# Attention tail and normalisation work moved off the vector engine: tail values folded into the residual input on the scalar and gpsimd engines, and row and query normalisation redistributed

A Trainium2 kernel in raw Bass, reviewed for correctness before it was run.

## The reference

~~~python
import numpy as np
import jax
import jax.numpy as jnp
def _softmax(x, axis=-1):
    return jax.nn.softmax(x, axis=axis)
def _gelu(x):
    return jax.nn.gelu(x, approximate=True)
def _silu(x):
    return jax.nn.silu(x)
def _sigmoid(x):
    return jax.nn.sigmoid(x)
def _layernorm(x, axis=-1, eps=1e-05):
    m = jnp.mean(x, axis=axis, keepdims=True)
    v = jnp.var(x, axis=axis, keepdims=True)
    return (x - m) / jnp.sqrt(v + eps)
def _scatter_add(tgt, idx, src, axis=0):
    return tgt.at[idx].add(src)
def _segment_sum(src, seg, n):
    return jax.ops.segment_sum(src, seg, n)
kernel_name = 'mk_xattn_ffn_d1_seqx_r2_2a6144'
def setup_inputs(seed: int=0):
    np.random.seed(seed)
    _w = jnp.asarray
    def _rec_inputs():
        import jax
        import jax.numpy as jnp
        _rk = jax.random.key(seed)
        x = 0.0002417 + 0.9998 * jax.random.normal(jax.random.fold_in(_rk, 1), (1, 4096, 512), jnp.float32)
        _lenS = 4096 - jax.random.randint(jax.random.fold_in(_rk, 7), (1,), 0, max(1, 4096 // 4) + 1, jnp.int32)
        _lenS2 = 3202 - jax.random.randint(jax.random.fold_in(_rk, 8), (1,), 0, max(1, 3202 // 4) + 1, jnp.int32)
        _ctx_1024P = jax.random.normal(jax.random.fold_in(_rk, 11), (1, 16, 512), jnp.float32)
        _ctx_1024c = jax.random.dirichlet(jax.random.fold_in(_rk, 511), 0.3 * jnp.ones((16,), jnp.float32), (1, 3202))
        _ctx_1024t = jnp.einsum('bsk,bkd->bsd', _ctx_1024c, _ctx_1024P)
        _ctx_1024t = _ctx_1024t * jax.lax.rsqrt(jnp.mean(jnp.square(_ctx_1024t)) + 1e-12) * 0.953939
        ctx_1024 = 7.22013e-05 + 1.00017 * (_ctx_1024t + 0.3 * jax.random.normal(jax.random.fold_in(_rk, 611), (1, 3202, 512), jnp.float32))
        return (x, ctx_1024)
    x, ctx_1024 = _rec_inputs()
    def _L0_xattn_setup():
        import jax, jax.numpy as jnp
        import numpy as np
        D_MODEL = 512
        B, S = (4, 1024)
        key = jax.random.key(seed)
        ks = jax.random.split(key, 10)
        s = 1.0 / np.sqrt(D_MODEL)
        return {'k': jax.random.normal(ks[0], (B, S, D_MODEL), jnp.float32), 'v': jax.random.normal(ks[1], (B, S, D_MODEL), jnp.float32), 'q': jax.random.normal(ks[2], (B, S, D_MODEL), jnp.float32), 'Wk': jax.random.normal(ks[3], (D_MODEL, D_MODEL), jnp.float32) * s, 'Wv': jax.random.normal(ks[4], (D_MODEL, D_MODEL), jnp.float32) * s, 'bv': jnp.zeros((D_MODEL,), jnp.float32), 'Wq': jax.random.normal(ks[5], (D_MODEL, D_MODEL), jnp.float32) * s, 'bq': jnp.zeros((D_MODEL,), jnp.float32), 'Wo': jax.random.normal(ks[6], (D_MODEL, D_MODEL), jnp.float32) * s, 'bo': jnp.zeros((D_MODEL,), jnp.float32)}
    _L0_xattn_all = _L0_xattn_setup()
    _L0_xattn_in = {k: v for k, v in _L0_xattn_all.items() if k in ('Wk', 'Wv', 'bv', 'Wq', 'bq', 'Wo', 'bo')}
    del _L0_xattn_all
    def _L0_ffn_setup():
        import jax, jax.numpy as jnp
        import numpy as np
        E = 16
        K = 2
        LOAD = 1.0
        def _dispatch(xb, pb, cap):
            T, C = xb.shape
            top_k_probs, ei = jax.lax.top_k(pb, K)
            flat = ei.swapaxes(0, 1).ravel()
            one_hot = jax.nn.one_hot(flat, E, dtype=jnp.int32)
            pos = jnp.cumsum(one_hot, axis=0) * one_hot
            pos = pos.reshape(K, T, E).swapaxes(0, 1)
            pos = jnp.max(pos, axis=-1) - 1
            ei2 = flat.reshape(K, T).swapaxes(0, 1)
            xr = jnp.repeat(xb, K, axis=0)
            buf = jnp.zeros((E, cap, C), xb.dtype)
            buf = buf.at[ei2.ravel(), pos.ravel()].set(xr, mode='drop')
            return (top_k_probs, pos, ei2, buf)
        def _collect(eo_b, ei_b, pos_b, tk_b):
            out = eo_b[ei_b, pos_b]
            return jnp.sum(tk_b[..., None] * out, axis=1)
        key = jax.random.key(seed)
        k1, k2, k3, k4, k5 = jax.random.split(key, 5)
        B, T, C, H = (8, 2048, 512, 256)
        n_layer = 12
        x = jax.random.normal(k1, (B, T, C), dtype=jnp.float32)
        w_router = jax.random.normal(k2, (C, E), dtype=jnp.float32) * 0.02
        w_fc = jax.random.normal(k3, (E, C, H), dtype=jnp.float32) * 0.02
        w_gate = jax.random.normal(k4, (E, C, H), dtype=jnp.float32) * 0.02
        w_proj = jax.random.normal(k5, (E, H, C), dtype=jnp.float32) * (0.02 * (2 * n_layer) ** (-0.5))
        return {'x': x, 'w_router': w_router, 'w_fc': w_fc, 'w_gate': w_gate, 'w_proj': w_proj}
    _L0_ffn_all = _L0_ffn_setup()
    _L0_ffn_in = {k: v for k, v in _L0_ffn_all.items() if k in ('w_router', 'w_fc', 'w_gate', 'w_proj')}
    del _L0_ffn_all
    return {'x': x, 'ctx_1024': ctx_1024, 'L0_xattn_Wk': _L0_xattn_in['Wk'], 'L0_xattn_Wv': _L0_xattn_in['Wv'], 'L0_xattn_bv': _L0_xattn_in['bv'], 'L0_xattn_Wq': _L0_xattn_in['Wq'], 'L0_xattn_bq': _L0_xattn_in['bq'], 'L0_xattn_Wo': _L0_xattn_in['Wo'], 'L0_xattn_bo': _L0_xattn_in['bo'], 'L0_ffn_w_router': _L0_ffn_in['w_router'], 'L0_ffn_w_fc': _L0_ffn_in['w_fc'], 'L0_ffn_w_gate': _L0_ffn_in['w_gate'], 'L0_ffn_w_proj': _L0_ffn_in['w_proj']}
def reference(x, ctx_1024, L0_xattn_Wk, L0_xattn_Wv, L0_xattn_bv, L0_xattn_Wq, L0_xattn_bq, L0_xattn_Wo, L0_xattn_bo, L0_ffn_w_router, L0_ffn_w_fc, L0_ffn_w_gate, L0_ffn_w_proj):
    import jax
    import jax.numpy as jnp
    def _L0_xattn_ref(k, v, q, Wk, Wv, bv, Wq, bq, Wo, bo):
        import jax, jax.numpy as jnp
        import numpy as np
        D_MODEL = 512
        B, S = (4, 1024)
        kp = jnp.einsum('bsd,ed->bse', k, Wk)
        vp = jnp.einsum('bsd,ed->bse', v, Wv) + bv
        qp = jnp.einsum('bsd,ed->bse', q, Wq) + bq
        scale = 1.0 / jnp.sqrt(jnp.float32(kp.shape[-1]))
        scores = jnp.einsum('bqd,bkd->bqk', qp, kp) * scale
        probs = jax.nn.softmax(scores, axis=-1)
        ctx = jnp.einsum('bqk,bkd->bqd', probs, vp)
        return jnp.einsum('bqd,ed->bqe', ctx, Wo) + bo
    def _L0_ffn_ref(x, w_router, w_fc, w_gate, w_proj):
        import jax, jax.numpy as jnp
        import numpy as np
        E = 16
        K = 2
        LOAD = 1.0
        def _dispatch(xb, pb, cap):
            T, C = xb.shape
            top_k_probs, ei = jax.lax.top_k(pb, K)
            flat = ei.swapaxes(0, 1).ravel()
            one_hot = jax.nn.one_hot(flat, E, dtype=jnp.int32)
            pos = jnp.cumsum(one_hot, axis=0) * one_hot
            pos = pos.reshape(K, T, E).swapaxes(0, 1)
            pos = jnp.max(pos, axis=-1) - 1
            ei2 = flat.reshape(K, T).swapaxes(0, 1)
            xr = jnp.repeat(xb, K, axis=0)
            buf = jnp.zeros((E, cap, C), xb.dtype)
            buf = buf.at[ei2.ravel(), pos.ravel()].set(xr, mode='drop')
            return (top_k_probs, pos, ei2, buf)
        def _collect(eo_b, ei_b, pos_b, tk_b):
            out = eo_b[ei_b, pos_b]
            return jnp.sum(tk_b[..., None] * out, axis=1)
        B, T, C = x.shape
        cap = int(LOAD * K * max(1, T / E))
        g = jnp.einsum('btc,ce->bte', x, w_router)
        gate_probs = jax.nn.softmax(g, axis=-1)
        top_k_probs, positions, indices, expert_inputs = jax.vmap(lambda xb, pb: _dispatch(xb, pb, cap))(x, gate_probs)
        expert_inputs = jnp.swapaxes(expert_inputs, 0, 1).reshape(E, B * cap, C)
        gg = jnp.einsum('enc,ech->enh', expert_inputs, w_gate)
        h = jnp.einsum('enc,ech->enh', expert_inputs, w_fc)
        h = jax.nn.silu(gg) * h
        o = jnp.einsum('enh,ehc->enc', h, w_proj)
        expert_outputs = jnp.swapaxes(o.reshape(E, B, cap, C), 0, 1)
        y = jax.vmap(_collect)(expert_outputs, indices, positions, top_k_probs)
        return y
    x = x + _L0_xattn_ref(ctx_1024, ctx_1024, _layernorm(x, axis=-1), L0_xattn_Wk, L0_xattn_Wv, L0_xattn_bv, L0_xattn_Wq, L0_xattn_bq, L0_xattn_Wo, L0_xattn_bo)
    x = x + _L0_ffn_ref(_layernorm(x, axis=-1), L0_ffn_w_router, L0_ffn_w_fc, L0_ffn_w_gate, L0_ffn_w_proj)
    return x
_drawn_inputs = setup_inputs
def setup_inputs(seed=0):
    import zlib
    import numpy as np
    out = dict(_drawn_inputs(seed))
    spreads = {'L0_xattn_bv': (0.0, 0.1), 'L0_xattn_bq': (0.0, 0.362), 'L0_xattn_bo': (0.0, 0.1)}
    factors = {'L0_ffn_w_router': 8.0, 'L0_ffn_w_fc': 8.0, 'L0_ffn_w_gate': 8.0, 'L0_ffn_w_proj': 8.0}
    for name, (base, spread) in spreads.items():
        noise = np.random.default_rng([zlib.crc32(name.encode()), seed]).standard_normal(out[name].shape)
        drawn = base * np.exp(spread * noise) if base else spread * noise
        out[name] = jnp.asarray(drawn.astype(out[name].dtype))
    for name, factor in factors.items():
        out[name] = (out[name] * factor).astype(out[name].dtype)
    return out
~~~

## The kernel before

This version passed the check below.

Parts that the change does not touch are left out, as marked.

~~~python
from contextlib import ExitStack
import concourse.bass as bass
from concourse import mybir
ALU = mybir.AluOpType
ACT = mybir.ActivationFunctionType
AX_X = mybir.AxisListType.X
F32, F16, BF16, I32 = mybir.dt.float32, mybir.dt.float16, mybir.dt.bfloat16, mybir.dt.int32
P = 128
EPS = 1e-5
XN_S = 2.0 ** 10
W_S = 2.0 ** 10
CTX_S = 2.0 ** 7
PR_LN = 15
H_S = 2.0 ** 4
OV_S = 2.0 ** 10
LAST_S = 2.0 ** 2
LN2 = 0.6931471805599453
def three_passes(pe, out, stationary, moving, first, last):
    s_hi, s_lo = stationary
    m_hi, m_lo = moving
    pe.matmul(out, s_hi, m_hi, start=first, stop=False)
    pe.matmul(out, s_hi, m_lo, start=False, stop=False)
    return pe.matmul(out, s_lo, m_hi, start=False, stop=last)
def build(nc, x, ctx_in, Wk, Wv, bv, Wq, bq, Wo, bo, w_router, w_fc, w_gate, w_proj, out):
    _, T, D = x.shape
    S = ctx_in.shape[1]
    E, _, H = w_fc.shape
    KT = D // P
    NT = T // P
    G4 = 4
    NK = S // P
    TAIL = S - NK * P
    CAP = 2 * T // E
    SM = float(D) ** -0.5
# ... lines 35 to 38 left out
    Y_PAD = T
    Y_LAST = T + CAP
    y_dram = nc.dram_tensor("y_dram", [T + CAP + E, D], F32, kind="Internal").ap()
    rows_dram = nc.dram_tensor("rows_dram", [T, 2 * D], F16, kind="Internal").ap()
    blocks_q = nc.dram_tensor("blocks_q", [P, 2 * D], F16, kind="Internal").ap()
    blocks_r = nc.dram_tensor("blocks_r", [P, 2 * D], F16, kind="Internal").ap()
    TW = 8
    tbl_dram = nc.dram_tensor("tbl_dram", [2 * E * CAP, TW], F32, kind="Internal").ap()
    with ExitStack() as whole:
        def sem(name):
            return whole.enter_context(nc.semaphore(name))
        def sb(name, shape, dt, ctx=whole):
            return ctx.enter_context(nc.sbuf_tensor(name, shape, dt))
# ... lines 52 to 56 left out
        PP = sb("PP", [P, NT, 2], F32)
# ... lines 58 to 67 left out
        with ExitStack() as attn:
            S_PAD = -(-S // 16) * 16
# ... lines 70 to 82 left out
def setup(nc, v):
# ... lines 84 to 91 left out
    NC = NK // G4
    assert NK == G4 * NC + 1
    with ExitStack() as c:
# ... lines 95 to 125 left out
        NB = 6
        bank = [c.enter_context(nc.psum_tensor(f"bank{i}", [P, 512], F32)) for i in range(NB)]
        turn = [c.enter_context(nc.psum_tensor(f"turn{i}", [P, 2 * D], F16)) for i in range(2)]
# ... lines 129 to 162 left out
        with nc.Block() as block:
# ... lines 164 to 186 left out
            def _(pool):
# ... lines 188 to 209 left out
                pool.wait_ge(i_pe, 2 * G4 * (NC - 1))
                pool.tensor_copy(cT[:, NC % 2, :, P:P + TAIL], cT_tail[:]).then_inc(tl_put, 1)
            @block.scalar
            def _(act):
# ... lines 214 to 217 left out
                def ctx_high(n):
                    act.wait_ge(s_c[n % G4], 16 * (n // G4 + 2))
                    if n >= 2:
                        act.wait_ge(t_pe, job["c", n - 2] + 1)
                    act.activation(c16[:, n % 2, 0:D], c_raw[:, n % G4, :], ACT.Copy, scale=CTX_S).then_inc(c_hi, 1)
                def query_high(t):
                    if t:
                        act.wait_ge(t_pe, job["x", 0] + 1)
                    act.wait_ge(xs_ready, t + 1)
                    act.activation(q16[:, 0:D], xqs[:], ACT.Copy, scale=XN_S).then_inc(x_hi, 1)
                def item_high(n, kind, j, cols=512):
                    i = at[n, kind, j]
                    act.wait_ge(i_pe, i + 1)
                    out = kT[:, j, 512 * n:512 * n + cols] if kind == "k" else vv[:, G4 * n + j, 0, :]
                    act.activation(out, item_bank(i)[:, 0:cols], ACT.Copy, scale=1.0 / W_S).then_inc(i_hi, 1)
                def turned(kind, n):
                    i = job[kind, n]
# ... lines 235 to 237 left out
                    act.activation(turned_to(kind, n), turn[0][:].rearrange("p (q c) -> p q c", c=P),
                                   ACT.Copy).then_inc(t_act, 1)
                act.wait_ge(s_const, 5)
                act.activation(ident16[:], ident[:], ACT.Copy).then_inc(id_rdy, 1)
                for u in range(KT):
                    act.wait_ge(wo_pe, u + 1)
                    act.activation(woT[:, u, :], bank[u][:], ACT.Copy).then_inc(wo_sb, 1)
                act.wait_ge(tl_t, 1)
                act.activation(cT_tail[:, 0:KT, :], bank[3][:, 0:KT * TAIL].rearrange("p (t c) -> p t c", c=TAIL),
                               ACT.Copy, scale=CTX_S).then_inc(tl_hi, 1)
                for u in range(KT):
                    act.wait_ge(w_pe, u + 1)
                    act.activation(g_w[:, u, 0, :], g_bank[u][:], ACT.Copy, scale=W_S).then_inc(w_hi, 1)
                    if u == 0:
                        ctx_high(0)
# ... lines 253 to 256 left out
                for u in range(KT):
                    act.wait_ge(w_pe, KT + u + 1)
                    act.activation(m_w[:, u, 0, :], m_bank[u][:], ACT.Copy, scale=W_S).then_inc(w_hi, 1)
                turned("c", 2)
                act.wait_ge(bo_pe, 1)
                act.activation(bo_row[:], bo_bank[:], ACT.Copy).then_inc(bo_done, 1)
                for i in range(TAIL):
                    act.wait_ge(vt_pe, i + 1)
                    act.activation(v_tail[:, i, :], vt_bank[i][:], ACT.Copy, scale=1.0 / W_S).then_inc(vt_out, 1)
                for n in range(NC):
                    late = None
# ... lines 268 to 289 left out
            def _(dve):
                def ctx_low(n):
                    dve.wait_ge(c_hi, n + 1)
                    dve.scalar_tensor_tensor(out=c16[:, n % 2, D:2 * D], in0=c_raw[:, n % G4, :], scalar=CTX_S,
                                             in1=c16[:, n % 2, 0:D], op0=ALU.mult, op1=ALU.subtract).then_inc(c_lo, 1)
                def item_low(n, kind, j, cols=512):
                    i = at[n, kind, j]
# ... lines 297 to 299 left out
                    dve.scalar_tensor_tensor(out=low, in0=item_bank(i)[:, 0:cols], scalar=1.0 / W_S, in1=high,
                                             op0=ALU.mult, op1=ALU.subtract).then_inc(i_lo, 1)
                def turned(kind, n):
                    i = job[kind, n]
# ... lines 304 to 331 left out
                for k in range(KT):
                    dve.tensor_scalar(w_q[:, k, :], w_q[:, k, :], wq_m[:, k:k + 1], None, ALU.add).then_inc(wq_rdy, 1)
                dve.wait_ge(tl_hi, 1)
                dve.scalar_tensor_tensor(out=cT_tail[:, KT:2 * KT, :],
                                         in0=bank[3][:, 0:KT * TAIL].rearrange("p (t c) -> p t c", c=TAIL),
                                         scalar=CTX_S, in1=cT_tail[:, 0:KT, :],
                                         op0=ALU.mult, op1=ALU.subtract).then_inc(tl_lo, 1)
                def query(t, k):
                    if k == 0:
# ... lines 341 to 344 left out
                        dve.drain()
                        dve.tensor_scalar(var_e[:], mv[:, 1:2], EPS, None, ALU.add).then_inc(ve_ready, 1)
                    if k == 1:
                        dve.wait_ge(rstd_ready, t + 1)
                        dve.tensor_scalar(shift[:], mv[:, 0:1], rstd[:], 1.0, ALU.mult, ALU.subtract)
                        dve.drain()
                        dve.tensor_scalar(xqs[:], xq[:], rstd[:], shift[:], ALU.mult, ALU.subtract).then_inc(xs_ready, 1)
                    if k == 3:
                        dve.wait_ge(x_hi, t + 1)
                        dve.scalar_tensor_tensor(out=q16[:, D:2 * D], in0=xqs[:], scalar=XN_S, in1=q16[:, 0:D],
                                                 op0=ALU.mult, op1=ALU.subtract).then_inc(x_lo, 1)
                ctx_low(0)
                ctx_low(1)
                for u in range(KT):
                    dve.wait_ge(w_hi, u + 1)
                    dve.scalar_tensor_tensor(out=g_w[:, u, 1, :], in0=g_bank[u][:], scalar=W_S, in1=g_w[:, u, 0, :],
                                             op0=ALU.mult, op1=ALU.subtract).then_inc(w_lo, 1)
                turned("c", 1)
                for n in range(2, G4):
                    ctx_low(n)
                for u in range(KT):
                    dve.wait_ge(w_hi, KT + u + 1)
                    dve.scalar_tensor_tensor(out=m_w[:, u, 1, :], in0=m_bank[u][:], scalar=W_S, in1=m_w[:, u, 0, :],
                                             op0=ALU.mult, op1=ALU.subtract).then_inc(w_lo, 1)
                turned("c", 3)
                for n in range(NC):
# ... lines 371 to 499 left out
def attend(nc, v):
# ... lines 501 to 504 left out
    D, S, KT, NT, NK, TAIL, E, CAP, SM = (v[n] for n in ("D", "S", "KT", "NT", "NK", "TAIL", "E", "CAP", "SM"))
# ... lines 506 to 511 left out
    CH = 4
    NCH = -(-NK // CH)
    chunk = [(CH * c, min(CH * (c + 1), NK)) for c in range(NCH)]
    groups = ((0, 2 * CH), (2 * CH, 4 * CH), (4 * CH, NK))
    NG = len(groups)
    SKIP = float(1 << 20)
    BL = 32
    NB = P // BL
# ... lines 520 to 522 left out
    with ExitStack() as c_:
# ... lines 524 to 527 left out
        rm = buf("rm", [P, CH, P], F32)
        rm1 = buf("rm1", [P, P], F32)
        mx = buf("mx", [P, 1], F32)
        diag = buf("diag", [P, P], F32)
        m_b = buf("m_b", [P, P], F32)
        ones_f = buf("ones_f", [P, P], F32)
        e_bias = buf("e_bias", [P, 1], F32)
        s_tail = buf("s_tail", [P, TAIL], F32)
        p_tail = buf("p_tail", [P, TAIL], F32)
        p_held = buf("p_held", [P, TAIL], F32)
        sum4 = buf("sum4", [P, CH, P], F32)
        sum1 = buf("sum1", [P, P], F32)
        rs_v = buf("rs_v", [P, 1], F32)
        rinv = buf("rinv", [P, 1], F32)
        x_in = buf("x_in", [P, D], F32)
        xb = buf("xb", [P, D], F32)
        x1 = buf("x1", [P, D], F32)
        xs2 = buf("xs2", [P, D], F32)
        row16 = buf("row16", [P, 2 * D], F16)
# ... lines 547 to 583 left out
        sc = [c_.enter_context(nc.psum_tensor(f"sc{i}", [P, 512], F32)) for i in range(3)]
        acc = c_.enter_context(nc.psum_tensor("acc", [P, 512], F32))
        ps_m = c_.enter_context(nc.psum_tensor("ps_m", [P, 512], F32))
        ps_x = c_.enter_context(nc.psum_tensor("ps_x", [P, 512], F32))
        ps_y = c_.enter_context(nc.psum_tensor("ps_y", [P, 512], F32))
# ... lines 589 to 591 left out
        sc_cp = sem("sc_cp")
        rm_rdy, mx_pe, dg_rdy, mb_pe, mb_rdy = sem("rm_rdy"), sem("mx_pe"), sem("dg_rdy"), sem("mb_pe"), sem("mb_rdy")
        st_rdy, pt_rdy = sem("st_rdy"), sem("pt_rdy")
        sub_rdy, ex_rdy = sem("sub_rdy"), sem("ex_rdy")
        p_hi, p_lo = sem("p_hi"), sem("p_lo")
        pv_part = sem("pv_part")
        sum_rdy, rs_pe = sem("sum_rdy"), sem("rs_pe")
        rb_rdy, rb_out, r_in = sem("rb_rdy"), sem("rb_out"), sem("r_in")
        qb_rdy, qb_out = sem("qb_rdy"), sem("qb_out")
        rinv_rdy = sem("rinv_rdy")
        x_ld = sem("x_ld")
        xb_rdy = sem("xb_rdy")
        x1_rdy = sem("x1_rdy")
        x1_out = sem("x1_out")
        mv_rdy = sem("mv_rdy")
        rs_rdy = sem("rs_rdy")
        xs_rdy = sem("xs_rdy")
        xs_hi = sem("xs_hi")
        xs_lo = sem("xs_lo")
# ... lines 611 to 626 left out
        with nc.Block() as block:
            @block.sync
            def _(sp):
                def load_xq(t):
                    wait_for(sp, q_xs, t - 2)
                    sp.dma_start(xq[:], x_t[bass.ds(t, 1)].rearrange("a p c -> p (a c)")).then_inc(q_ld, 16)
                def load_x(t):
                    sp.dma_start(x_in[:], x_t[bass.ds(t, 1)].rearrange("a p c -> p (a c)")).then_inc(x_ld, 16)
                def store_x1(t):
                    sp.wait_ge(x1_rdy, t + 1)
                    sp.dma_start(y_dram[bass.ds(P * t, P), :], x1[:]).then_inc(x1_out, 16)
                def store_rows(t):
                    sp.wait_ge(xs_lo, t + 1)
                    sp.dma_start(rows_dram[bass.ds(P * t, P), :], row16[:]).then_inc(r_out, 16)
                def blocks_in(dest, blocks, done):
                    for i in range(NB):
                        sp.dma_start(dest[BL * i:BL * (i + 1)].rearrange("d k (g c) -> d k g c", c=BL),
                                     blocks.rearrange("(g d) (k i c) -> i d k g c", d=BL, i=NB, c=BL)[i]).then_inc(done, 16)
                def store_row_blocks(t):
                    sp.wait_ge(rb_rdy, t + 1)
                    sp.dma_start(blocks_r, row_bl[:]).then_inc(rb_out, 16)
                def load_row_blocks(t):
                    sp.wait_ge(rb_out, 16 * (t + 1))
                    blocks_in(xrT, blocks_r, r_in)
                def turn_query(t):
                    sp.wait_ge(qb_rdy, t - 1)
                    sp.dma_start(blocks_q, q_bl[:]).then_inc(qb_out, 16)
                    sp.wait_ge(qb_out, 16 * (t - 1))
# ... lines 655 to 661 left out
                def step(t, post, more_x, more_q, turn_q):
                    if more_x:
                        sp.wait_ge(xb_rdy, t + 1)
                        load_x(t + 1)
                    if post:
# ... lines 667 to 691 left out
            def _(pool):
# ... lines 693 to 702 left out
                pool.iota(tok_all[:], [[P, NT], [0, 2]], base=0, channel_multiplier=1,
                          allow_small_or_imprecise_dtypes=True).then_inc(a_const, 1)
                pool.memset(ones_f[:], 1.0).then_inc(a_const, 1)
                pool.memset(e_bias[:], PR_LN * LN2).then_inc(a_const, 1)
                pool.wait_ge(a_const, 12)
                pool.affine_select(out=before[:], in_=before[:], compare_op=ALU.is_gt, fill=0.0, base=0,
                                   pattern=[[1, P]], channel_multiplier=-1).then_inc(a_const, 1)
                def add_bias(t):
                    pool.wait_ge(x_ld, 16 * (t + 1))
                    wait_for(pool, x1_rdy, t)
                    pool.tensor_tensor(xb[:], x_in[:], bo_row[:], ALU.add).then_inc(xb_rdy, 1)
                def deviation(t):
                    pool.wait_ge(mv_rdy, t + 1)
                    pool.tensor_tensor(rstd[:], var_e[:], nhalf[:], ALU.pow).then_inc(rs_rdy, 1)
                def scatter(t):
                    wait_for(pool, scat, 32 * t)
                    pool.wait_ge(idx_rdy, t + 1)
                    pool.tensor_tensor(idf[:], ia[:], ic[:], ALU.add)
                    pool.tensor_copy(tok[:, :, 0], tok_all[:, bass.ds(t, 1), :].rearrange("p a k -> p (a k)"))
                    pool.tensor_copy(tok[:, :, 1], P12[:, bass.ds(t, 1), :].rearrange("p a k -> p (a k)"))
                    pool.drain()
                    pool.tensor_copy(idx[:], idf[:])
                    pool.drain()
                    for k in range(2):
                        pool.indirect_dma_start(tbl_dram, bass.IndirectOffsetOnAxis(ap=idx[:, k:k + 1], axis=0),
                                                tok[:, k, :], None, bounds_check=2 * E * CAP - 1,
                                                oob_is_err=False).then_inc(scat, 16)
                def deviation_q(t):
                    pool.wait_ge(q_var, t - 1)
                    pool.tensor_tensor(rstd_q[:], var_q[:], nhalf[:], ALU.pow).then_inc(q_rstd, 1)
                def sums(t, h):
                    for c in range(1, NCH):
                        a, b = chunk[c]
                        pool.wait_ge(ex_rdy, NG * t + group_of(a) + 1)
                        before_it = s_T[h][:, 0:CH, :] if c == 1 else sum4[:, 0:b - a, :]
                        pool.tensor_tensor(sum4[:, 0:b - a, :], before_it, s_T[h][:, a:b, :], ALU.add)
                        pool.drain()
                    pool.tensor_tensor(sum4[:, 0:2, :], sum4[:, 0:2, :], sum4[:, 2:4, :], ALU.add)
                    pool.drain()
                    wait_for(pool, rs_pe, t)
                    pool.tensor_tensor(sum1[:], sum4[:, 0, :], sum4[:, 1, :], ALU.add).then_inc(sum_rdy, 1)
                def step(t, h, post, more, more_q, placed=True):
                    if post:
                        deviation(t - 1)
                        add_bias(t)
                    if post and placed:
                        scatter(t - 2)
                    if more_q:
                        deviation_q(t + 2)
                    if more:
                        sums(t + 1, 1 - h)
                add_bias(0)
                sums(0, 0)
                step(0, 0, False, True, True)
                step(1, 1, True, True, True, False)
                with pool.Fori(1, NT // 2 - 1) as m:
                    for h in range(2):
                        step(2 * m + h, h, True, True, True)
                step(NT - 2, 0, True, True, False)
                step(NT - 1, 1, True, False, False)
                deviation(NT - 1)
# ... lines 764 to 767 left out
            def _(act):
                def copied(t, h, c):
# ... lines 770 to 774 left out
                    act.activation(s_T[h][:, a:b, :].rearrange("p k c -> p (k c)"), sc[c % 3][:, 0:(b - a) * P],
                                   ACT.Copy).then_inc(sc_cp, 1)
                def tail_exp(t):
                    act.wait_ge(st_rdy, t + 1)
                    wait_for(act, rinv_rdy, t)
                    act.activation(p_tail[:], s_tail[:], ACT.Exp, bias=e_bias[:], scale=SM / (XN_S * CTX_S)).then_inc(pt_rdy, 1)
                def exponentials(t, h, g):
                    a, b = groups[g]
                    act.wait_ge(sub_rdy, NG * t + g + 1)
                    act.activation(s_T[h][:, a:b, :], s_T[h][:, a:b, :], ACT.Exp, bias=e_bias[:],
                                   scale=SM / (XN_S * CTX_S)).then_inc(ex_rdy, 1)
                def high(t, h, g):
                    a, b = groups[g]
                    act.wait_ge(ex_rdy, NG * t + g + 1)
                    if not isinstance(t, int) or t > 0:
                        act.wait_ge(pv_part, NG * (t - 1) + g + 1)
                    act.activation(pT[:, 0, a:b, :], s_T[h][:, a:b, :], ACT.Copy).then_inc(p_hi, 1)
                def rows_high(t):
                    act.wait_ge(xs_rdy, t + 1)
                    wait_for(act, r_out, 16 * t)
                    wait_for(act, rb_rdy, t)
                    act.activation(row16[:, 0:D], xs2[:], ACT.Copy, scale=XN_S).then_inc(xs_hi, 1)
                def router_sum(t):
                    act.wait_ge(oh_rdy, t + 1)
                    act.activation(rex[:], lg[:], ACT.Exp, bias=negm[:],
                                   accum_out=s_exp[:])
                    act.activation(e_two[:], m12[:, 1:2], ACT.Exp, bias=negm[:]).then_inc(rx_done, 1)
                def query_high(t):
                    act.wait_ge(q_xs, t - 1)
                    wait_for(act, qb_rdy, t - 2)
                    act.activation(q16[:, 0:D], xqs[:], ACT.Copy, scale=XN_S).then_inc(q_hi, 1)
                def step(t, h, post, more, more_q, copies=True):
                    for c in range(NCH if more and copies else 0):
                        copied(t + 1, 1 - h, c)
                        if c == 2 and post:
                            rows_high(t - 1)
                        if c == 4 and more_q:
                            query_high(t + 2)
                    if post and not more:
                        rows_high(t - 1)
                    if more:
                        tail_exp(t + 1)
                        exponentials(t + 1, 1 - h, 0)
                        exponentials(t + 1, 1 - h, 1)
                        high(t + 1, 1 - h, 0)
                    if more:
                        exponentials(t + 1, 1 - h, 2)
                        high(t + 1, 1 - h, 1)
                    if post:
                        router_sum(t - 1)
                    if more:
                        high(t + 1, 1 - h, 2)
                act.wait_ge(a_wr, 16)
                act.activation(w_r16[:, :, 0, :], w_r[:], ACT.Copy, scale=W_S).then_inc(wr_hi, 1)
                act.wait_ge(a_const, 13)
                for c in range(NCH):
# ... lines 831 to 856 left out
            def _(dve):
# ... lines 858 to 864 left out
                def shift(t, h, more_q):
# ... lines 866 to 873 left out
                    wait_for(dve, pt_rdy, t)
                    dve.tensor_scalar(s_tail[:], ps_x[:, P:P + TAIL], mx[:], None, ALU.subtract).then_inc(st_rdy, 1)
                    if more_q:
                        query_blocks(t + 1)
# ... lines 878 to 880 left out
                    for g, (a, b) in enumerate(groups):
                        dve.tensor_tensor(s_T[h][:, a:b, :], s_T[h][:, a:b, :], m_b[:].unsqueeze(1).to_broadcast([P, b - a, P]),
                                          ALU.subtract).then_inc(sub_rdy, 1)
                def low(t, h, g):
                    a, b = groups[g]
                    dve.wait_ge(p_hi, NG * t + g + 1)
                    dve.tensor_tensor(pT[:, 1, a:b, :], s_T[h][:, a:b, :], pT[:, 0, a:b, :], ALU.subtract).then_inc(p_lo, 1)
                def inverse(t):
                    dve.wait_ge(pt_rdy, t + 1)
                    dve.tensor_tensor(rs_v[:], p_tail[:, 0:1], p_tail[:, 1:2], ALU.add)
                    dve.tensor_copy(p_held[:], p_tail[:])
                    dve.drain()
                    dve.wait_ge(rs_pe, t + 1)
                    dve.tensor_tensor(rs_v[:], ps_y[:, P:P + 1], rs_v[:], ALU.add)
                    dve.drain()
                    dve.tensor_scalar(rs_v[:], rs_v[:], CTX_S, None, ALU.mult)
                    dve.drain()
                    dve.reciprocal(rinv[:], rs_v[:]).then_inc(rinv_rdy, 1)
                def residual(t):
                    dve.wait_ge(pv_part, NG * (t + 1))
                    dve.wait_ge(xb_rdy, t + 1)
                    wait_for(dve, x1_out, 16 * t)
                    for i in range(TAIL):
                        dve.scalar_tensor_tensor(out=x1[:], in0=v_tail[:, i, :], scalar=p_held[:, i:i + 1],
                                                 in1=x1[:] if i else acc[:], op0=ALU.mult, op1=ALU.add)
                        dve.drain()
                    dve.scalar_tensor_tensor(out=x1[:], in0=x1[:], scalar=rinv[:], in1=xb[:],
                                             op0=ALU.mult, op1=ALU.add).then_inc(x1_rdy, 1)
                    dve.drain()
                    dve.bn_stats(st6[:], x1[:])
                    dve.drain()
                    dve.bn_aggr(mv[:], st6[:])
                    dve.drain()
                    dve.tensor_scalar(var_e[:], mv[:, 1:2], EPS, None, ALU.add).then_inc(mv_rdy, 1)
                def normed(t):
                    dve.wait_ge(rs_rdy, t + 1)
                    dve.tensor_scalar(xs2[:], x1[:], mv[:, 0:1], rstd[:], ALU.subtract, ALU.mult).then_inc(xs_rdy, 1)
                def rows_low(t):
                    dve.wait_ge(xs_hi, t + 1)
                    dve.scalar_tensor_tensor(out=row16[:, D:2 * D], in0=xs2[:], scalar=XN_S, in1=row16[:, 0:D],
                                             op0=ALU.mult, op1=ALU.subtract).then_inc(xs_lo, 1)
                def row_blocks(t):
                    dve.transpose(row_bl[:], row16[:]).then_inc(rb_rdy, 1)
                def query_blocks(t):
                    dve.transpose(q_bl[:], q16[:]).then_inc(qb_rdy, 1)
                def choose(k, logits):
                    dve.reduce_max(m12[:, k:k + 1], logits[:], AX_X)
                    dve.drain()
                    dve.scalar_tensor_tensor(out=hit[:], in0=logits[:], scalar=m12[:, k:k + 1], in1=rev[:],
# ... lines 930 to 950 left out
                def place(t):
# ... lines 952 to 964 left out
                    dve.reduce_sum(ib[:], sel[:], AX_X)
                    dve.drain()
                    dve.tensor_copy(PP[:, bass.ds(t, 1), :].rearrange("p a k -> p (a k)"), ib[:])
                    dve.tensor_scalar(ic[:], ib[:], float(CAP), SKIP, ALU.is_ge, ALU.mult)
                    dve.tensor_tensor(ib[:], ib[:], sg[:], ALU.mult)
                    dve.drain()
                    dve.tensor_tensor(ia[:], ia[:], ib[:], ALU.add).then_inc(idx_rdy, 1)
                def query(t, c):
                    if c == 3:
                        dve.wait_ge(q_ld, 16 * (t - 1))
                        dve.bn_stats(st_q[:], xq[:])
                        dve.drain()
                        dve.bn_aggr(mv_q[:], st_q[:])
                        dve.drain()
                        dve.tensor_scalar(var_q[:], mv_q[:, 1:2], EPS, None, ALU.add).then_inc(q_var, 1)
                    if c == 4:
                        dve.wait_ge(q_rstd, t - 1)
                        dve.tensor_scalar(shift_q[:], mv_q[:, 0:1], rstd_q[:], 1.0, ALU.mult, ALU.subtract)
                        dve.drain()
                        dve.tensor_scalar(xqs[:], xq[:], rstd_q[:], shift_q[:], ALU.mult, ALU.subtract).then_inc(q_xs, 1)
                    if c == 5:
                        dve.wait_ge(q_hi, t - 1)
                        dve.scalar_tensor_tensor(out=q16[:, D:2 * D], in0=xqs[:], scalar=XN_S, in1=q16[:, 0:D],
                                                 op0=ALU.mult, op1=ALU.subtract).then_inc(q_lo, 1)
                def step(t, h, post, more, more_q, placed=True):
                    if post:
                        residual(t - 1)
                    for c in range(NCH if more else 0):
                        maximum(t + 1, 1 - h, c)
                        if c == 1 and post and placed:
                            place(t - 2)
                        if c == 2 and post:
                            normed(t - 1)
                            rows_low(t - 1)
                        if c == 3 and post:
                            row_blocks(t - 1)
                        if more_q:
                            query(t + 2, c)
                    if not more:
                        place(t - 2)
                        normed(t - 1)
                        rows_low(t - 1)
                        dve.drain()
                        row_blocks(t - 1)
                    inverse(t)
                    if more:
                        shift(t + 1, 1 - h, more_q)
                    if post:
                        route(t - 1)
                    for g in range(NG if more else 0):
                        low(t + 1, 1 - h, g)
                dve.wait_ge(wr_hi, 1)
                dve.scalar_tensor_tensor(out=w_r16[:, :, 1, :], in0=w_r[:], scalar=W_S, in1=w_r16[:, :, 0, :],
                                         op0=ALU.mult, op1=ALU.subtract).then_inc(wr_lo, 1)
                dve.wait_ge(a_const, 13)
                for c in range(NCH):
# ... lines 1021 to 1030 left out
                    low(1, 1, g)
                step(1, 1, True, True, True, False)
                with dve.Fori(1, NT // 2 - 1) as m:
                    for h in range(2):
                        step(2 * m + h, h, True, True, True)
                step(NT - 2, 0, True, True, False)
                step(NT - 1, 1, True, False, False)
                place(NT - 2)
                residual(NT - 1)
                normed(NT - 1)
                rows_low(NT - 1)
                dve.drain()
                row_blocks(NT - 1)
                route(NT - 1)
                place(NT - 1)
                dve.wait_ge(tot_pe, 1)
                dve.tensor_copy(tot1[:], ps_y[:, 0:E])
            @block.tensor
            def _(pe):
# ... lines 1050 to 1072 left out
                def spread(t):
                    pe.wait_ge(dg_rdy, t + 1)
                    wait_for(pe, rinv_rdy, t)
                    pe.matmul(ps_y[:, 0:P], ones_f[:], diag[:], start=True, stop=True).then_inc(mb_pe, 1)
                def row_sum(t):
                    pe.wait_ge(sum_rdy, t + 1)
                    pe.wait_ge(mb_rdy, t + 1)
                    pe.matmul(ps_y[:, P:P + 1], sum1[:], ones_f[:, 0:1], start=True, stop=True).then_inc(rs_pe, 1)
                def times_values(t, post, more):
                    wait_for(pe, x1_rdy, t)
# ... lines 1083 to 1149 left out
def experts(nc, v):
# ... lines 1151 to 1154 left out
    D, KT, NT, E, CAP, H = (v[n] for n in ("D", "KT", "NT", "E", "CAP", "H"))
    raw_g, raw_f, raw_p, wg_in, wf_in, wp_in = (v[n] for n in ("raw_g", "raw_f", "raw_p", "wg_in", "wf_in", "wp_in"))
    R12, PP, P12, OH2, tot1 = (v[n] for n in ("R12", "PP", "P12", "OH2", "tot1"))
    J = CAP // P
    HT = H // P
    PER = 2
    Q = 32
    assert E <= Q
    NY = NT // PER
    with ExitStack() as c_:
# ... lines 1165 to 1201 left out
        pg = [c_.enter_context(nc.psum_tensor(f"pg{i}", [P, 512], F32)) for i in range(4)]
        po = [c_.enter_context(nc.psum_tensor(f"po{i}", [P, 512], F32)) for i in range(2)]
        tp = [c_.enter_context(nc.psum_tensor(f"tp{i}", [P, 2 * KT * P], F16)) for i in range(2)]
# ... lines 1205 to 1231 left out
        with nc.Block() as block:
# ... lines 1233 to 1269 left out
            def _(pool):
# ... lines 1271 to 1276 left out
                def gather(e):
                    wait_for(pool, tp_pe, J * (e - 1))
                    for j in range(J):
                        pool.indirect_dma_start(rows[:, e % 2, 2 * D * j:2 * D * (j + 1)], None, rows_dram,
                                                bass.IndirectOffsetOnAxis(ap=gidx[:, e, j:j + 1], axis=0),
                                                bounds_check=T - 1, oob_is_err=False).then_inc(g0_in[j] if e == 0 else g_in[e % 2], 16)
                def scatter(e):
                    for j in range(J):
                        wait_for(pool, o_out[j], 16 * e)
                    for j in range(J):
                        pool.wait_ge(o_ev, J * e + j + 1)
                        pool.indirect_dma_start(y_dram, bass.IndirectOffsetOnAxis(ap=sidx[:, e, j:j + 1], axis=0),
                                                o_sb[:, e % 2, j, :], None, bounds_check=Y_LAST + E - 1, oob_is_err=True,
                                                compute_op=ALU.add).then_inc(o_out[j], 16)
                pool.memset(w_3[:], 0.0).then_inc(q_zero, 1)
                pool.memset(last_o[:], 0.0).then_inc(q_zero, 1)
# ... lines 1293 to 1301 left out
            def _(act):
                def gf_high(e, b):
                    wait_for(act, u_pe, 4 * (e - 1))
                    act.wait_ge(wg_in, 16 * (e + 1))
                    act.activation(wg[:, b, :, 0, :], raw_g[:], ACT.Copy, scale=W_S).then_inc(wgh, 1)
                    act.wait_ge(wf_in, 16 * (e + 1))
                    act.activation(wf[:, b, :, 0, :], raw_f[:], ACT.Copy, scale=W_S).then_inc(wgh, 1)
                def p_high(e, b):
                    wait_for(act, o_pe, J * (e - 1))
                    act.wait_ge(wp_in, 16 * (e + 1))
                    act.activation(wp[:, b, :, 0, :], raw_p[:], ACT.Copy, scale=W_S).then_inc(wph, 1)
                def gate_tanh(e, h):
                    act.wait_ge(u_pe, 4 * e + 2 * h + 1)
                    wait_for(act, h_rdy, 2 * e)
                    act.activation(th[:, h, :], pg[2 * h][:], ACT.Tanh, scale=0.5 / (XN_S * W_S)).then_inc(th_rdy, 1)
                def rows_T(e, j, b):
                    act.wait_ge(tp_pe, J * e + j + 1)
                    act.activation(xT[:, b, j].rearrange("p h k c -> p (h k c)"), tp[j % 2][:],
                                   ACT.Copy).then_inc(xt_act, 1)
                def out_rows(e, j, b, bank=None):
                    act.wait_ge(p_rdy, e + 1)
                    act.wait_ge(o_pe, J * e + j + 1)
                    wait_for(act, o_out[j], 16 * (e - 1))
                    act.activation(o_sb[:, b, j, :], (bank or po[j % 2])[:], ACT.Copy, scale=p_now[:, b, j:j + 1]).then_inc(o_ev, 1)
                gf_high(0, 0)
                rows_T(0, 0, 0)
# ... lines 1328 to 1358 left out
                for i in range(NT // 8):
                    act.wait_ge(wt_pe, i + 1)
                    act.activation(wT[:, 8 * i:8 * (i + 1), :], tp[i % 2][0:3 * Q, :].rearrange("e (n c) -> e n c", c=P),
                                   ACT.Copy).then_inc(wt_sb, 1)
                act.wait_ge(last_in, 48)
                act.activation(last_h[:], last_o[:], ACT.Copy, scale=LAST_S).then_inc(last_hi, 1)
                act.wait_ge(last_hi, 1)
                for i in (0, 2):
                    act.activation(last_3[Q * i:Q * (i + 1), :], last_h[Q * i:Q * (i + 1), :], ACT.Copy).then_inc(last_hi, 1)
                for n in range(NY):
                    act.wait_ge(y_add, PER * (n + 1))
# ... lines 1370 to 1587 left out
_INS = ["x", "ctx_1024", "L0_xattn_Wk", "L0_xattn_Wv", "L0_xattn_bv", "L0_xattn_Wq", "L0_xattn_bq", "L0_xattn_Wo",
        "L0_xattn_bo", "L0_ffn_w_router", "L0_ffn_w_fc", "L0_ffn_w_gate", "L0_ffn_w_proj"]
def kernel(**inputs):
# ... lines 1591 to 1596 left out
    for name in _INS:
        a = _np.ascontiguousarray(inputs[name])
        arrays[f"in_{name}_dram"] = a
        args.append(nc.dram_tensor(f"in_{name}_dram", a.shape, _mybir.dt.from_np(a.dtype), kind="ExternalInput").ap())
    out = nc.dram_tensor("out_0_dram", inputs["x"].shape, _mybir.dt.float32, kind="ExternalOutput").ap()
# ... lines 1602 to 1605 left out
~~~

## The change

The vector engine carries too much per-tile work in `attend`, so this version moves some of it to other engines. The contribution of the two tail keys is computed on the scalar engine as `v_rel` and added into `xb` by gpsimd, which leaves one fused vector instruction for the residual. Centring and scaling of the rows moves to scalar activations, with `XN_S` folded into `rstd`. The query shift is computed on gpsimd and the normalised query is produced by one Identity activation.

~~~diff
--- before.py
+++ after.py
@@ -533,9 +533,12 @@
         ones_f = buf("ones_f", [P, P], F32)
         e_bias = buf("e_bias", [P, 1], F32)
         s_tail = buf("s_tail", [P, TAIL], F32)
         p_tail = buf("p_tail", [P, TAIL], F32)
-        p_held = buf("p_held", [P, TAIL], F32)
+        p_rel = buf("p_rel", [P, TAIL], F32)
+        v_rel = buf("v_rel", [P, TAIL, D], F32)
+        neg_mean = buf("neg_mean", [P, 1], F32)
+        mr_q = buf("mr_q", [P, 1], F32)
         sum4 = buf("sum4", [P, CH, P], F32)
         sum1 = buf("sum1", [P, P], F32)
         rs_v = buf("rs_v", [P, 1], F32)
         rinv = buf("rinv", [P, 1], F32)
@@ -597,9 +600,9 @@
         pv_part = sem("pv_part")
         sum_rdy, rs_pe = sem("sum_rdy"), sem("rs_pe")
         rb_rdy, rb_out, r_in = sem("rb_rdy"), sem("rb_out"), sem("r_in")
         qb_rdy, qb_out = sem("qb_rdy"), sem("qb_out")
-        rinv_rdy = sem("rinv_rdy")
+        rinv_rdy, vr_rdy = sem("rinv_rdy"), sem("vr_rdy")
         x_ld = sem("x_ld")
         xb_rdy = sem("xb_rdy")
         x1_rdy = sem("x1_rdy")
         x1_out = sem("x1_out")
@@ -709,9 +712,14 @@
                                    pattern=[[1, P]], channel_multiplier=-1).then_inc(a_const, 1)
                 def add_bias(t):
                     pool.wait_ge(x_ld, 16 * (t + 1))
                     wait_for(pool, x1_rdy, t)
-                    pool.tensor_tensor(xb[:], x_in[:], bo_row[:], ALU.add).then_inc(xb_rdy, 1)
+                    pool.tensor_tensor(xb[:], x_in[:], bo_row[:], ALU.add)
+                    for i in range(TAIL):
+                        pool.drain()
+                        pool.wait_ge(vr_rdy, TAIL * t + i + 1)
+                        added = pool.tensor_tensor(xb[:], xb[:], v_rel[:, i, :], ALU.add)
+                    added.then_inc(xb_rdy, 1)
                 def deviation(t):
                     pool.wait_ge(mv_rdy, t + 1)
                     pool.tensor_tensor(rstd[:], var_e[:], nhalf[:], ALU.pow).then_inc(rs_rdy, 1)
                 def scatter(t):
@@ -728,9 +736,13 @@
                                                 tok[:, k, :], None, bounds_check=2 * E * CAP - 1,
                                                 oob_is_err=False).then_inc(scat, 16)
                 def deviation_q(t):
                     pool.wait_ge(q_var, t - 1)
-                    pool.tensor_tensor(rstd_q[:], var_q[:], nhalf[:], ALU.pow).then_inc(q_rstd, 1)
+                    pool.tensor_tensor(rstd_q[:], var_q[:], nhalf[:], ALU.pow)
+                    pool.drain()
+                    pool.tensor_tensor(mr_q[:], mv_q[:, 0:1], rstd_q[:], ALU.mult)
+                    pool.drain()
+                    pool.tensor_tensor(shift_q[:], ones_f[:, 0:1], mr_q[:], ALU.subtract).then_inc(q_rstd, 1)
                 def sums(t, h):
                     for c in range(1, NCH):
                         a, b = chunk[c]
                         pool.wait_ge(ex_rdy, NG * t + group_of(a) + 1)
@@ -743,16 +755,15 @@
                     pool.tensor_tensor(sum1[:], sum4[:, 0, :], sum4[:, 1, :], ALU.add).then_inc(sum_rdy, 1)
                 def step(t, h, post, more, more_q, placed=True):
                     if post:
                         deviation(t - 1)
-                        add_bias(t)
                     if post and placed:
                         scatter(t - 2)
                     if more_q:
                         deviation_q(t + 2)
                     if more:
                         sums(t + 1, 1 - h)
-                add_bias(0)
+                    add_bias(t)
                 sums(0, 0)
                 step(0, 0, False, True, True)
                 step(1, 1, True, True, True, False)
                 with pool.Fori(1, NT // 2 - 1) as m:
@@ -789,20 +800,30 @@
                     if not isinstance(t, int) or t > 0:
                         act.wait_ge(pv_part, NG * (t - 1) + g + 1)
                     act.activation(pT[:, 0, a:b, :], s_T[h][:, a:b, :], ACT.Copy).then_inc(p_hi, 1)
                 def rows_high(t):
+                    act.wait_ge(mv_rdy, t + 1)
+                    wait_for(act, rb_rdy, t)
+                    act.activation(xs2[:], x1[:], ACT.Identity, bias=neg_mean[:]).then_inc(xs_rdy, 1)
                     act.wait_ge(xs_rdy, t + 1)
+                    act.wait_ge(rs_rdy, t + 1)
                     wait_for(act, r_out, 16 * t)
-                    wait_for(act, rb_rdy, t)
-                    act.activation(row16[:, 0:D], xs2[:], ACT.Copy, scale=XN_S).then_inc(xs_hi, 1)
+                    act.activation(row16[:, 0:D], xs2[:], ACT.Copy, scale=rstd[:]).then_inc(xs_hi, 1)
+                def tail_values(t):
+                    act.wait_ge(rinv_rdy, t + 1)
+                    wait_for(act, xb_rdy, t)
+                    for i in range(TAIL):
+                        act.activation(v_rel[:, i, :], v_tail[:, i, :], ACT.Copy, scale=p_rel[:, i:i + 1]).then_inc(vr_rdy, 1)
                 def router_sum(t):
                     act.wait_ge(oh_rdy, t + 1)
                     act.activation(rex[:], lg[:], ACT.Exp, bias=negm[:],
                                    accum_out=s_exp[:])
                     act.activation(e_two[:], m12[:, 1:2], ACT.Exp, bias=negm[:]).then_inc(rx_done, 1)
                 def query_high(t):
+                    act.wait_ge(q_rstd, t - 1)
+                    wait_for(act, qb_rdy, t - 2)
+                    act.activation(xqs[:], xq[:], ACT.Identity, bias=shift_q[:], scale=rstd_q[:]).then_inc(q_xs, 1)
                     act.wait_ge(q_xs, t - 1)
-                    wait_for(act, qb_rdy, t - 2)
                     act.activation(q16[:, 0:D], xqs[:], ACT.Copy, scale=XN_S).then_inc(q_hi, 1)
                 def step(t, h, post, more, more_q, copies=True):
                     for c in range(NCH if more and copies else 0):
                         copied(t + 1, 1 - h, c)
@@ -811,9 +832,11 @@
                         if c == 4 and more_q:
                             query_high(t + 2)
                     if post and not more:
                         rows_high(t - 1)
+                        tail_values(t)
                     if more:
+                        tail_values(t)
                         tail_exp(t + 1)
                         exponentials(t + 1, 1 - h, 0)
                         exponentials(t + 1, 1 - h, 1)
                         high(t + 1, 1 - h, 0)
@@ -887,38 +910,35 @@
                     dve.tensor_tensor(pT[:, 1, a:b, :], s_T[h][:, a:b, :], pT[:, 0, a:b, :], ALU.subtract).then_inc(p_lo, 1)
                 def inverse(t):
                     dve.wait_ge(pt_rdy, t + 1)
                     dve.tensor_tensor(rs_v[:], p_tail[:, 0:1], p_tail[:, 1:2], ALU.add)
-                    dve.tensor_copy(p_held[:], p_tail[:])
                     dve.drain()
                     dve.wait_ge(rs_pe, t + 1)
                     dve.tensor_tensor(rs_v[:], ps_y[:, P:P + 1], rs_v[:], ALU.add)
                     dve.drain()
                     dve.tensor_scalar(rs_v[:], rs_v[:], CTX_S, None, ALU.mult)
                     dve.drain()
-                    dve.reciprocal(rinv[:], rs_v[:]).then_inc(rinv_rdy, 1)
+                    dve.reciprocal(rinv[:], rs_v[:])
+                    dve.drain()
+                    wait_for(dve, vr_rdy, TAIL * t)
+                    dve.tensor_scalar(p_rel[:], p_tail[:], rinv[:], CTX_S, ALU.mult, ALU.mult).then_inc(rinv_rdy, 1)
                 def residual(t):
                     dve.wait_ge(pv_part, NG * (t + 1))
                     dve.wait_ge(xb_rdy, t + 1)
                     wait_for(dve, x1_out, 16 * t)
-                    for i in range(TAIL):
-                        dve.scalar_tensor_tensor(out=x1[:], in0=v_tail[:, i, :], scalar=p_held[:, i:i + 1],
-                                                 in1=x1[:] if i else acc[:], op0=ALU.mult, op1=ALU.add)
-                        dve.drain()
-                    dve.scalar_tensor_tensor(out=x1[:], in0=x1[:], scalar=rinv[:], in1=xb[:],
+                    wait_for(dve, xs_rdy, t)
+                    dve.scalar_tensor_tensor(out=x1[:], in0=acc[:], scalar=rinv[:], in1=xb[:],
                                              op0=ALU.mult, op1=ALU.add).then_inc(x1_rdy, 1)
                     dve.drain()
                     dve.bn_stats(st6[:], x1[:])
                     dve.drain()
                     dve.bn_aggr(mv[:], st6[:])
                     dve.drain()
-                    dve.tensor_scalar(var_e[:], mv[:, 1:2], EPS, None, ALU.add).then_inc(mv_rdy, 1)
-                def normed(t):
-                    dve.wait_ge(rs_rdy, t + 1)
-                    dve.tensor_scalar(xs2[:], x1[:], mv[:, 0:1], rstd[:], ALU.subtract, ALU.mult).then_inc(xs_rdy, 1)
+                    dve.tensor_scalar(neg_mean[:], mv[:, 0:1], -1.0, None, ALU.mult)
+                    dve.tensor_scalar(var_e[:], mv[:, 1:2], EPS, XN_S ** -2, ALU.add, ALU.mult).then_inc(mv_rdy, 1)
                 def rows_low(t):
                     dve.wait_ge(xs_hi, t + 1)
-                    dve.scalar_tensor_tensor(out=row16[:, D:2 * D], in0=xs2[:], scalar=XN_S, in1=row16[:, 0:D],
+                    dve.scalar_tensor_tensor(out=row16[:, D:2 * D], in0=xs2[:], scalar=rstd[:], in1=row16[:, 0:D],
                                              op0=ALU.mult, op1=ALU.subtract).then_inc(xs_lo, 1)
                 def row_blocks(t):
                     dve.transpose(row_bl[:], row16[:]).then_inc(rb_rdy, 1)
                 def query_blocks(t):
@@ -970,19 +990,15 @@
                     dve.drain()
                     dve.tensor_tensor(ia[:], ia[:], ib[:], ALU.add).then_inc(idx_rdy, 1)
                 def query(t, c):
                     if c == 3:
+                        wait_for(dve, q_xs, t - 2)
                         dve.wait_ge(q_ld, 16 * (t - 1))
                         dve.bn_stats(st_q[:], xq[:])
                         dve.drain()
                         dve.bn_aggr(mv_q[:], st_q[:])
                         dve.drain()
                         dve.tensor_scalar(var_q[:], mv_q[:, 1:2], EPS, None, ALU.add).then_inc(q_var, 1)
-                    if c == 4:
-                        dve.wait_ge(q_rstd, t - 1)
-                        dve.tensor_scalar(shift_q[:], mv_q[:, 0:1], rstd_q[:], 1.0, ALU.mult, ALU.subtract)
-                        dve.drain()
-                        dve.tensor_scalar(xqs[:], xq[:], rstd_q[:], shift_q[:], ALU.mult, ALU.subtract).then_inc(q_xs, 1)
                     if c == 5:
                         dve.wait_ge(q_hi, t - 1)
                         dve.scalar_tensor_tensor(out=q16[:, D:2 * D], in0=xqs[:], scalar=XN_S, in1=q16[:, 0:D],
                                                  op0=ALU.mult, op1=ALU.subtract).then_inc(q_lo, 1)
@@ -993,17 +1009,15 @@
                         maximum(t + 1, 1 - h, c)
                         if c == 1 and post and placed:
                             place(t - 2)
                         if c == 2 and post:
-                            normed(t - 1)
-                            rows_low(t - 1)
+                                rows_low(t - 1)
                         if c == 3 and post:
                             row_blocks(t - 1)
                         if more_q:
                             query(t + 2, c)
                     if not more:
                         place(t - 2)
-                        normed(t - 1)
                         rows_low(t - 1)
                         dve.drain()
                         row_blocks(t - 1)
                     inverse(t)
@@ -1036,9 +1050,8 @@
                 step(NT - 2, 0, True, True, False)
                 step(NT - 1, 1, True, False, False)
                 place(NT - 2)
                 residual(NT - 1)
-                normed(NT - 1)
                 rows_low(NT - 1)
                 dve.drain()
                 row_blocks(NT - 1)
                 route(NT - 1)
~~~

## The check

The check is the build for the chip, then a run in the instruction-level simulator with its race detector on. The run must end, and the outputs must be finite and agree with the reference within bounds. The ways it can end:

A. it passes
B. a data race: two accesses to the same memory (SBUF, PSUM or DRAM) that nothing orders, a PSUM bank conflict among them
C. a semaphore race: a wait that different increments can meet, or an increment or clear that is not ordered with a wait and can change what the wait sees
D. deadlock or hang: instructions wait on each other for ever, whether the build finds the cycle, the simulator stops, or the run times out
E. NaN or inf turns up in an output or on the way
F. wrong values: finite, but they differ from the reference by more than the check allows
G. a read of memory that was never written or still holds another tile's data, or an access out of bounds
H. the build refuses the kernel: no space, an operand or instruction that the hardware rules do not allow, or a check of the builder such as low-precision accumulation
I. the chip stops the program with an error

## The review, before the run

**Least trusted place: the scale of the tail term.** `cT_tail` is written with `scale=CTX_S`, `g_w` with `scale=W_S`, and `v_tail` is evacuated with `scale=1.0 / W_S`. So `v_tail` holds CTX_S times the true value, the same scale as `vv` and therefore `acc`. The vt matmul itself is not shown, but the scale of its operands follows from these lines.

`inverse` multiplies the sum by `CTX_S` before `reciprocal`, so `rinv = 1/(128·sum)`.

- Before: `(v_tail·p + acc)·rinv + xb`. The tail term is `v_tail·p·rinv`, and the 128 cancels.
- After: `tensor_scalar(p_rel[:], p_tail[:], rinv[:], CTX_S, ALU.mult, ALU.mult)` gives `p/sum`. Then `v_rel = v_tail·p/sum` is added to `xb`, which `residual` does not multiply by `rinv`.

The new tail term is exactly 128 times the old one, whatever the hidden lines hold.

Size of the error: S = 3202 and TAIL = 2. A typical probability is about 3e-4 and values are near unit size. Two keys give roughly 5e-4 to 7e-4, and 128 times that is near 0.08 on an `x1` of unit spread. That moves the layernorm and the router logits. It flips top-2 choices and capacity positions, after which whole FFN rows differ. All values stay finite.

**Deadlock.** `add_bias(t)` now ends gpsimd step t, after `sums(t+1)`. SP's step t still opens with `sp.wait_ge(xb_rdy, t + 1)`, so its later DMAs start late.

- Visible chain: `inverse(t)` → `rinv_rdy` → `tail_values(t)` → `vr_rdy` → `add_bias(t)` → `residual(t)` in vector step t+1. This is acyclic.
- `inverse(t)` waits for `vr_rdy` at 2t, which is the previous tile.
- A cycle would need SP to load query t+2, or PE to run router t-1 ahead of `spread(t+1)`, behind that wait. Separate `more_q` and `turn_q` flags suggest that query loads run one step ahead. `route(t-1)` sits after `shift`, which suggests the router comes late on PE. These lines are hidden, so some risk remains.
- Last step: with `more` false, ACT still calls `tail_values(t)`, and gpsimd runs `add_bias(NT-1)` before `deviation(NT-1)`.

**Buffers and semaphores checked.**

- `v_rel`: ACT waits `xb_rdy` at t before rewriting. gpsimd waits `TAIL * t + i + 1`. Two increments per tile match.
- `p_rel` and `p_tail`: `rinv_rdy` now sits on the `p_rel` write, so `tail_exp(t+1)` cannot overwrite `p_tail` early. `p_rel` is protected by `vr_rdy`.
- `xb`: `wait_for(pool, x1_rdy, t)` protects the reuse. Drains separate the in-place adds, and only the last add increments `xb_rdy`.
- `x1` and `neg_mean`: `residual` waits `xs_rdy` and `x1_out`. `neg_mean` is written before the instruction that raises `mv_rdy`.
- `rstd`, `var_e`: the reads finish through `xs_hi` and `rows_low` before the next `mv_rdy`.
- `xs2`, `row16`: `rb_rdy` and `r_out` are waited for before reuse.
- `mv_q`, `rstd_q`, `shift_q`: the new `wait_for(dve, q_xs, t - 2)` orders the rewrites. `xqs` is rewritten only after `qb_rdy`.
- ACT waits on its own `xs_rdy` and `q_xs` before reading back what it wrote.
- `acc`: PE still waits `x1_rdy`, so there is no new PSUM sharing.

**Other numerics.** `(var+EPS)·XN_S^-2` to the power -1/2 gives `XN_S·rstd`, correct for both row halves. `shift_q = 1 - mean·rstd` with Identity reproduces the old `xq·rstd - (mean·rstd - 1)`. These are sound.

**Build.** `v_rel` adds 4 KiB per partition and there is one more semaphore. A per-partition `scale` on Copy is already used in `experts`. Total SBUF use is not visible.

Chances: A 5%, B 5%, C 2%, D 14%, E 1%, F 68%, G 1%, H 4%, I 0%.

Forecast: F

## The result

The version gave wrong values.

~~~text
output 0 (1, 4096, 512): relative error 5.775e-01 (under 2e-2 is asked for); farthest at (0, 2155, 256): 9.358109474182129 for -17.265972137451172
~~~

## The repair

A later version passed the same check. Against the failing version:

~~~diff
--- before.py
+++ after.py
@@ -914,19 +914,19 @@
                     dve.drain()
                     dve.wait_ge(rs_pe, t + 1)
                     dve.tensor_tensor(rs_v[:], ps_y[:, P:P + 1], rs_v[:], ALU.add)
                     dve.drain()
                     dve.tensor_scalar(rs_v[:], rs_v[:], CTX_S, None, ALU.mult)
                     dve.drain()
                     dve.reciprocal(rinv[:], rs_v[:])
                     dve.drain()
                     wait_for(dve, vr_rdy, TAIL * t)
-                    dve.tensor_scalar(p_rel[:], p_tail[:], rinv[:], CTX_S, ALU.mult, ALU.mult).then_inc(rinv_rdy, 1)
+                    dve.tensor_scalar(p_rel[:], p_tail[:], rinv[:], None, ALU.mult).then_inc(rinv_rdy, 1)
                 def residual(t):
                     dve.wait_ge(pv_part, NG * (t + 1))
                     dve.wait_ge(xb_rdy, t + 1)
                     wait_for(dve, x1_out, 16 * t)
                     wait_for(dve, xs_rdy, t)
                     dve.scalar_tensor_tensor(out=x1[:], in0=acc[:], scalar=rinv[:], in1=xb[:],
                                              op0=ALU.mult, op1=ALU.add).then_inc(x1_rdy, 1)
                     dve.drain()
                     dve.bn_stats(st6[:], x1[:])
~~~

## Why

The fault is one factor in `inverse`: `tensor_scalar(p_rel[:], p_tail[:], rinv[:], CTX_S, ALU.mult, ALU.mult)`. It undoes the 1/`CTX_S` held in `rinv`, which the values multiplied by `p_rel` still need.

**What scale the tail values have.** The tail context is evacuated with `scale=CTX_S`, the combined weights `g_w` with `scale=W_S`. `v_tail` is taken out of PSUM with `scale=1.0 / W_S`. Only the weight scale is undone, so `v_tail` is 128 times the true value. `vv` is evacuated with the same factor, so `acc` is on that scale too. The matmuls that form `v_tail` are left out, but the old code adds `v_tail` times `p_held` directly to `acc`. That requires one scale for both, and that version passed.

**Where the scale used to cancel.** `inverse` multiplies the row sum by `CTX_S` before `dve.reciprocal`, so `rinv` is 1/(128·sum). The old `residual` multiplied the whole of `acc` plus tail by `rinv`. The 128 in the values met the 1/128 in `rinv`.

**What the new code computes.**

- `p_rel` = p · 1/(128·sum) · 128 = p/sum.
- `v_rel` = `v_tail` · p/sum = 128 · (true value) · p/sum.
- gpsimd adds `v_rel` to `xb`, and `residual` computes `acc * rinv + xb`. Nothing divides `xb` by 128.

The attention part from `acc` stays right. The contribution of the two tail keys enters `x1` at 128 times its proper size, an excess of 127 times the tail term, in every row of every tile. `x1` is stored to `y_dram` as the residual and feeds the layer norm, the router and the expert rows. The excess therefore reaches the output directly and through the normed rows that feed the router and the experts. The values stay finite, and the comparison reports a relative error of 5.775e-01 against 2e-2.

**The repair.** The only line changed replaces `CTX_S, ALU.mult, ALU.mult` by `None, ALU.mult`. Then `p_rel` = p/(128·sum) and `v_rel` is the true tail contribution, ready to be added beside `acc * rinv`. This cures the arithmetic; the check's bound is untouched. The repaired version passes with everything else in the change in place. The moved row and query normalisation, the new order of `add_bias`, and the added waits and semaphore therefore did not cause this failure.

**Not settled.** The output does not show how much of the error is the shift of `x1` itself and how much comes from changed expert choices or capacity positions. The reported element differs by about 26.6, far more than a tail term of ordinary weight would give. Changed routing, or a row in which a tail key weighs heavily, could account for it, but no run above separates them.

## On a chip

Yes. The build accepted the instructions and the factor is plain arithmetic, so a chip should compute the same oversized tail term, and the factor itself raises no error. This rests on the kernel's code; no chip run is shown.

## The review in hindsight

The review named the fault and chose the right letter. The deciding step was to carry the scale of `v_tail` through both formulas: "The tail term is `v_tail·p·rinv`, and the 128 cancels" against "`v_rel = v_tail·p/sum` is added to `xb`, which `residual` does not multiply by `rinv`". Comparing the new tail term with the old one, in a version that passed, made the factor of 128 independent of the matmuls that are left out, as the review said.

Its figure of "near 0.08" for the error on `x1` is a rough estimate from a uniform probability, and no run measures it. The statement that the error "flips top-2 choices and capacity positions" is likewise probable but not shown.

The 14% left for a deadlock came from the new place of `add_bias`. The run ended with outputs, and the repair leaves that order alone and passes.

## What to carry to other kernels

When a term moves from inside a scaled sum to outside it, write the scale of each factor beside its name and multiply them out in the old and the new form. A reciprocal that already holds a compensating scale must be applied exactly once to data on that scale. A constant such as `CTX_S` in the new line needs a partner that it cancels. Here it cancelled the one in `rinv` and left the one in `v_tail` standing.
